# A change to a kernel

A Trainium2 kernel in Tile for eight cores. Each change is traced through the code before it is run; then its result is given, and at the end why.

## The reference

~~~python
import numpy as np
import jax
import jax.numpy as jnp
def _softmax(x, axis=-1):
    return jax.nn.softmax(x, axis=axis)
def _gelu(x):
    return jax.nn.gelu(x, approximate=True)
def _silu(x):
    return jax.nn.silu(x)
def _sigmoid(x):
    return jax.nn.sigmoid(x)
def _layernorm(x, axis=-1, eps=1e-5):
    m = jnp.mean(x, axis=axis, keepdims=True)
    v = jnp.var(x, axis=axis, keepdims=True)
    return (x - m) / jnp.sqrt(v + eps)
def _scatter_add(tgt, idx, src, axis=0):
    return tgt.at[idx].add(src)
def _segment_sum(src, seg, n):
    return jax.ops.segment_sum(src, seg, n)
kernel_name = 'mk_adj_resnorm_d2_adj_128_c4228a'
def setup_float32(seed: int = 0):
    np.random.seed(seed)
    _w = jnp.asarray
    def _rec_inputs():
        import jax
        import jax.numpy as jnp
        _gk = jax.random.key(0)
        x = -0.000929 + 1 * jax.random.normal(jax.random.fold_in(_gk, 1), (8192, 128), jnp.float32)
        _w = (1.0 + jnp.arange(8192, dtype=jnp.float32)) ** -0.5
        _w = _w / _w.mean()
        _pij = jnp.clip(0.000976562 * _w[:, None] * _w[None, :], 0.0, 1.0)
        _a = jax.random.uniform(jax.random.fold_in(_gk, 2), (8192, 8192)) < _pij
        _a = jnp.logical_or(_a, jnp.eye(8192, dtype=bool))
        _af = _a.astype(jnp.float32)
        _af = _af * jax.random.uniform(jax.random.fold_in(_gk, 3), (8192, 8192), jnp.float32, 0.05, 1)
        adj = _af
        return x, adj
    x, adj = _rec_inputs()
    def _L0_gnn_setup():
        import jax, jax.numpy as jnp
        import numpy as np
        N = 8192
        H = 128
        key = jax.random.key(0)
        k_x, k_A, k_W = jax.random.split(key, 3)
        x = jax.random.normal(k_x, (N, H), dtype=jnp.float32)
        A = jax.random.uniform(k_A, (N, N), dtype=jnp.float32)
        alpha = jnp.array([0.5], dtype=jnp.float32)
        bound = 1.0 / np.sqrt(H)
        W = jax.random.uniform(k_W, (H, H), dtype=jnp.float32, minval=-bound, maxval=bound)
        b = jnp.zeros((H,), dtype=jnp.float32)
        t = jnp.zeros((1,), dtype=jnp.float32)
        return {'t': t, 'x': x, 'A': A, 'alpha': alpha, 'W': W, 'b': b}
    _L0_gnn_all = _L0_gnn_setup()
    _L0_gnn_in = {k: v for k, v in _L0_gnn_all.items() if k in ('t', 'alpha', 'W', 'b', )}
    del _L0_gnn_all
    def _L1_gnn_setup():
        import jax, jax.numpy as jnp
        import numpy as np
        MIN_NORM = 1e-15
        PROJ_EPS = 1e-05
        C = 1.0
        def artanh(x):
            x = jnp.clip(x, -1.0 + 1e-07, 1.0 - 1e-07)
            return 0.5 * (jnp.log1p(x) - jnp.log1p(-x))
        def logmap0(p, c):
            sqrt_c = c ** 0.5
            norm = jnp.maximum(jnp.linalg.norm(p, axis=-1, keepdims=True), MIN_NORM)
            return p * (artanh(sqrt_c * norm) / (sqrt_c * norm))
        def expmap0(u, c):
            sqrt_c = c ** 0.5
            norm = jnp.maximum(jnp.linalg.norm(u, axis=-1, keepdims=True), MIN_NORM)
            return jnp.tanh(sqrt_c * norm) * u / (sqrt_c * norm)
        def proj(x, c):
            norm = jnp.maximum(jnp.linalg.norm(x, axis=-1, keepdims=True), MIN_NORM)
            maxnorm = (1.0 - PROJ_EPS) / c ** 0.5
            return jnp.where(norm > maxnorm, x / norm * maxnorm, x)
        def dense_att(x, adj, w, b):
            d = x.shape[-1]
            s_left = x @ w[:d]
            s_right = x @ w[d:]
            score = jax.nn.sigmoid(s_left[:, None] + s_right[None, :] + b[0])
            return adj * score
        key = jax.random.key(0)
        k1, k2, k3, k4 = jax.random.split(key, 4)
        n, d = (8192, 128)
        x = jax.random.normal(k1, (n, d), jnp.float32) * 0.01
        adj = (jax.random.uniform(k2, (n, n), jnp.float32) < 0.005).astype(jnp.float32)
        std = 1.0 / np.sqrt(2 * d)
        w_par = jax.random.normal(k3, (2 * d,), jnp.float32) * std
        w_chi = jax.random.normal(k4, (2 * d,), jnp.float32) * std
        b_par = jnp.zeros((1,), jnp.float32)
        b_chi = jnp.zeros((1,), jnp.float32)
        return {'x': x, 'adj': adj, 'w_par': w_par, 'b_par': b_par, 'w_chi': w_chi, 'b_chi': b_chi}
    _L1_gnn_all = _L1_gnn_setup()
    _L1_gnn_in = {k: v for k, v in _L1_gnn_all.items() if k in ('w_par', 'b_par', 'w_chi', 'b_chi', )}
    del _L1_gnn_all
    return {
        "x": x,
        "adj": adj,
        "L0_gnn_t": _L0_gnn_in["t"],
        "L0_gnn_alpha": _L0_gnn_in["alpha"],
        "L0_gnn_W": _L0_gnn_in["W"],
        "L0_gnn_b": _L0_gnn_in["b"],
        "L1_gnn_w_par": _L1_gnn_in["w_par"],
        "L1_gnn_b_par": _L1_gnn_in["b_par"],
        "L1_gnn_w_chi": _L1_gnn_in["w_chi"],
        "L1_gnn_b_chi": _L1_gnn_in["b_chi"],
    }
def reference_float32(x, adj, L0_gnn_t, L0_gnn_alpha, L0_gnn_W, L0_gnn_b, L1_gnn_w_par, L1_gnn_b_par, L1_gnn_w_chi, L1_gnn_b_chi):
    import jax
    import jax.numpy as jnp
    def _L0_gnn_ref(t, x, A, alpha, W, b):
        import jax, jax.numpy as jnp
        import numpy as np
        N = 8192
        H = 128
        a = alpha[0]
        A_prime = a * A
        diag = jnp.diagonal(A_prime) + (1.0 - a)
        A_prime = A_prime.at[jnp.arange(N), jnp.arange(N)].set(diag)
        out_degree = A_prime.sum(axis=1)
        inv_deg = jnp.where(out_degree == 0.0, 0.0, 1.0 / out_degree)
        x = inv_deg[:, None] * A_prime @ x
        x = x @ W.T + b
        return jax.nn.relu(x)
    def _L1_gnn_ref(x, adj, w_par, b_par, w_chi, b_chi):
        import jax, jax.numpy as jnp
        import numpy as np
        MIN_NORM = 1e-15
        PROJ_EPS = 1e-05
        C = 1.0
        def artanh(x):
            x = jnp.clip(x, -1.0 + 1e-07, 1.0 - 1e-07)
            return 0.5 * (jnp.log1p(x) - jnp.log1p(-x))
        def logmap0(p, c):
            sqrt_c = c ** 0.5
            norm = jnp.maximum(jnp.linalg.norm(p, axis=-1, keepdims=True), MIN_NORM)
            return p * (artanh(sqrt_c * norm) / (sqrt_c * norm))
        def expmap0(u, c):
            sqrt_c = c ** 0.5
            norm = jnp.maximum(jnp.linalg.norm(u, axis=-1, keepdims=True), MIN_NORM)
            return jnp.tanh(sqrt_c * norm) * u / (sqrt_c * norm)
        def proj(x, c):
            norm = jnp.maximum(jnp.linalg.norm(x, axis=-1, keepdims=True), MIN_NORM)
            maxnorm = (1.0 - PROJ_EPS) / c ** 0.5
            return jnp.where(norm > maxnorm, x / norm * maxnorm, x)
        def dense_att(x, adj, w, b):
            d = x.shape[-1]
            s_left = x @ w[:d]
            s_right = x @ w[d:]
            score = jax.nn.sigmoid(s_left[:, None] + s_right[None, :] + b[0])
            return adj * score
        x_tangent = logmap0(x, C)
        adj_att_par = dense_att(x_tangent, adj, w_par, b_par)
        adj_att_chi = dense_att(x_tangent, adj.T, w_chi, b_chi)
        support_t = adj_att_chi @ x_tangent + adj_att_par @ x_tangent
        return proj(expmap0(support_t, C), C)
    x = _layernorm(x + _L0_gnn_ref(L0_gnn_t, x, adj, L0_gnn_alpha, L0_gnn_W, L0_gnn_b), axis=-1)
    x = _layernorm(x + _L1_gnn_ref(x, adj, L1_gnn_w_par, L1_gnn_b_par, L1_gnn_w_chi, L1_gnn_b_chi), axis=-1)
    return x
_drawn_inputs = setup_float32
def setup_float32(seed=0):
    import zlib
    import numpy as np
    out = dict(_drawn_inputs(seed))
    spreads = {'L0_gnn_b': (0.0, 0.1)}
    factors = {'L1_gnn_w_par': 3.801, 'L1_gnn_w_chi': 4.306}
    for name, (base, spread) in spreads.items():
        noise = np.random.default_rng([zlib.crc32(name.encode()), seed]).standard_normal(out[name].shape)
        drawn = base * np.exp(spread * noise) if base else spread * noise
        out[name] = jnp.asarray(drawn.astype(out[name].dtype))
    for name, factor in factors.items():
        out[name] = (out[name] * factor).astype(out[name].dtype)
    return out
def setup_inputs():
    return {k: jnp.asarray(v).astype(jnp.bfloat16) for k, v in setup_float32(0).items()}
def reference(**inputs):
    out = reference_float32(**{k: v.astype(jnp.float32) for k, v in inputs.items()})
    return jax.tree.map(lambda v: v.astype(jnp.bfloat16), out)
~~~

## The kernel

This version passes the check below.

~~~python
from concourse import mybir, bass
from concourse.masks import make_identity
AF = mybir.ActivationFunctionType
ALU = mybir.AluOpType
BF = mybir.dt.bfloat16
F32 = mybir.dt.float32
F16 = mybir.dt.float16
N = 8192
H = 128
NC = 8
RPC = N // NC
NQ = 4
QR = RPC // NQ
QT = QR // 128
HP = H + 4
def input_shard_spec():
    return {}
def kernel(tc, ins, outs):
    nc = tc.nc
    x, adj, out = ins["x"], ins["adj"], outs[0]
    groups = [list(range(NC))]
    with (
        tc.sbuf_pool(name="const", bufs=1) as cp,
        tc.sbuf_pool(name="early", bufs=1) as early,
        tc.sbuf_pool(name="small", bufs=1) as sm,
        tc.psum_pool(name="pt", bufs=2) as pt,
        tc.psum_pool(name="pl", bufs=1) as pl,
        tc.psum_pool(name="psm", bufs=3) as psm,
        tc.psum_pool(name="psup", bufs=1) as psup,
    ):
        pid = nc.sync.partition_id()
        row0 = nc.sync.snap(pid * RPC)
        ident = cp.tile([128, 128], BF, name="ident")
        make_identity(nc, ident[:])
        AT = cp.tile([128, N // 128, RPC], BF, name="AT")
        xo = cp.tile([128, RPC // 128, H], BF, name="xo")
        every = [cp.tile([128, NC, QT, HP], BF, name=f"every{q}") for q in range(NQ)]
        scol = [cp.tile([128, NC, QT, 2], F32, name=f"scol{q}") for q in range(NQ)]
        rowp = cp.tile([128, 2, RPC], F16, name="rowp")
        x1s = cp.tile([128, RPC // 128, H], BF, name="x1s")
        al = cp.tile([128, 1], BF, name="al")
        nc.scalar.dma_start(out=al[:], in_=ins["L0_gnn_alpha"][None, :].broadcast_to([128, 1]))
        wn = cp.tile([128, 128], BF, name="wn")
        nc.scalar.dma_start(out=wn[:], in_=ins["L0_gnn_W"][:, :])
        bb = cp.tile([128, H], BF, name="bb")
        nc.scalar.dma_start(out=bb[:], in_=ins["L0_gnn_b"][None, :].broadcast_to([128, H]))
        b2 = cp.tile([128, 2], BF, name="b2")
        nc.scalar.dma_start(out=b2[:, 0:1], in_=ins["L1_gnn_b_par"][None, :].broadcast_to([128, 1]))
        nc.scalar.dma_start(out=b2[:, 1:2], in_=ins["L1_gnn_b_chi"][None, :].broadcast_to([128, 1]))
        wv = cp.tile([128, 4], BF, name="wv")
        for k, nm in enumerate(("L1_gnn_w_par", "L1_gnn_w_chi")):
            nc.scalar.dma_start(out=wv[:, k : k + 1], in_=ins[nm][0:H][:, None])
            nc.scalar.dma_start(out=wv[:, 2 + k : 3 + k], in_=ins[nm][H : 2 * H][:, None])
        alf = cp.tile([128, 2], F32, name="alf")
        nc.vector.tensor_copy(alf[:, 0:1], al[:])
        nc.vector.tensor_scalar(alf[:, 1:2], al[:], -1.0, 1.0, op0=ALU.mult, op1=ALU.add)
        b2f = cp.tile([128, 2], F32, name="b2f")
        nc.vector.tensor_copy(b2f[:], b2[:])
        wl = cp.tile([128, 2, 128], BF, name="wl")
        for k in range(2):
            nc.vector.tensor_copy(wl[:, k, :], wv[:, k : k + 1].broadcast_to([128, 128]))
        pw = psm.tile([128, 128], BF, name="pw", tag="ps")
        nc.tensor.transpose(pw[:], wn[:], ident[:])
        wt = cp.tile([128, 128], BF, name="wt")
        nc.vector.tensor_copy(wt[:], pw[:])
        pexp = cp.tile([128, 2 * QT], F32, name="pexp")
        nc.gpsimd.memset(pexp[:, 0:QT], 0.5)
        nc.gpsimd.memset(pexp[:, QT : 2 * QT], -0.5)
        zero = cp.tile([128, 512], BF, name="zero")
        nc.vector.memset(zero[:], 0.0)
        sup = psup.tile([128, RPC // 128, H], F32, name="sup")
        supf = sup[:].rearrange("p a b -> p (a b)")
        for k in range(2):
            nc.tensor.matmul(supf[:, k * 512 : (k + 1) * 512], zero[:, 0:128], zero[:], start=True, stop=False, skip_group_check=True)
        NP = 4
        PC = N // NP
        def layer0(q, ph0, xa):
            i0 = q * QR
            P = pl.tile([128, QT, 256], F32, name="P", tag="P")
            for t in range(QT):
                r0 = i0 + t * 128
                for pc in range(NP):
                    nat = ph0.tile([128, PC], BF, name="nat", tag="nat", bufs=4)
                    nc.sync.dma_start(out=nat[:], in_=adj[bass.ds(row0 + r0, 128), pc * PC : (pc + 1) * PC])
                    if q == 0 and t == 0:
                        nj = PC // 128
                        nc.sync.dma_start(
                            out=xa[:, pc * nj : (pc + 1) * nj, 0:H],
                            in_=x[pc * PC : (pc + 1) * PC, :].rearrange("(t p) c -> p t c", p=128),
                        )
                        if pc == 0:
                            nc.sync.dma_start(out=xo[:], in_=x[bass.ds(row0, RPC), :].rearrange("(t p) c -> p t c", p=128))
                    for g in range(PC // 1024):
                        tp = pt.tile([128, 8, 128], BF, name="tp", tag="tp")
                        for j in range(8):
                            c = g * 1024 + j * 128
                            nc.tensor.transpose(tp[:, j, :], nat[:, c : c + 128], ident[:])
                        jt = (pc * PC + g * 1024) // 128
                        dst = AT[:, jt : jt + 8, r0 : r0 + 128]
                        if q == 0 and (pc * PC // 1024 + g) % 3 == 2:
                            nc.scalar.copy(dst, tp[:])
                        else:
                            nc.vector.tensor_copy(dst, tp[:])
                        for j in range(8):
                            nc.tensor.matmul(
                                P[:, t, 0 : H + 1],
                                AT[:, jt + j, r0 : r0 + 128],
                                xa[:, jt + j, 0 : H + 1],
                                start=(jt + j == 0 and t == 0),
                                stop=(jt + j == N // 128 - 1),
                                skip_group_check=True,
                            )
            ti = q * QT
            xq = xo[:, ti : ti + QT, :]
            xs = sm.tile([128, QT, H], F32, name="xs")
            nc.vector.tensor_scalar(xs[:], xq, alf[:, 1:2], None, op0=ALU.mult)
            z = sm.tile([128, QT, H], BF, name="z")
            nc.vector.scalar_tensor_tensor(z[:], P[:, :, 0:H], alf[:, 0:1], xs[:], op0=ALU.mult, op1=ALU.add)
            dg = sm.tile([128, 3, QT], F32, name="dg")
            nc.vector.tensor_scalar(dg[:, 0, :], P[:, :, H : H + 1].rearrange("p t o -> p (t o)"), alf[:, 0:1], alf[:, 1:2], op0=ALU.mult, op1=ALU.add)
            nc.vector.tensor_scalar(dg[:, 1, :], dg[:, 0, :], 0.0, None, op0=ALU.is_equal)
            nc.vector.tensor_tensor(dg[:, 2, :], dg[:, 0, :], dg[:, 1, :], op=ALU.add)
            nc.vector.reciprocal(dg[:, 2, :], dg[:, 2, :])
            nc.vector.tensor_tensor(dg[:, 2, :], dg[:, 2, :], dg[:, 1, :], op=ALU.subtract)
            pz = psm.tile([128, QR], BF, name="pz", tag="ps")
            for t in range(QT):
                nc.tensor.transpose(pz[:, t * 128 : (t + 1) * 128], z[:, t, :], ident[:])
            zT = sm.tile([128, QR], BF, name="zT")
            nc.vector.tensor_copy(zT[:], pz[:])
            pu = psm.tile([128, QT, H], F32, name="pu", tag="ps")
            for t in range(QT):
                nc.tensor.matmul(pu[:, t, :], zT[:, t * 128 : (t + 1) * 128], wt[:], start=True, stop=True)
            u = sm.tile([128, QT, H], F32, name="u")
            for t in range(QT):
                nc.vector.scalar_tensor_tensor(u[:, t, :], pu[:, t, :], dg[:, 2, t : t + 1], bb[:], op0=ALU.mult, op1=ALU.add)
            y = sm.tile([128, QT, H], F32, name="y")
            nc.vector.scalar_tensor_tensor(y[:], u[:], 0.0, xq, op0=ALU.max, op1=ALU.add)
            st = sm.tile([128, QT, 6], F32, name="st")
            mv = sm.tile([128, QT, 2], F32, name="mv")
            for t in range(QT):
                nc.vector.bn_stats(out=st[:, t, :], in_=y[:, t, :])
                nc.vector.bn_aggr(out=mv[:, t, :], in_=st[:, t, :])
            pw_in = sm.tile([128, 2, QT], F32, name="pw_in")
            var = mv[:, :, 1:2].rearrange("p t o -> p (t o)")
            nc.vector.tensor_scalar(pw_in[:, 0, :], var, float(H), 0.0, op0=ALU.mult, op1=ALU.add)
            nc.vector.tensor_scalar(pw_in[:, 1, :], var, 1e-5, None, op0=ALU.add)
            pr = sm.tile([128, 2, QT], F32, name="pr")
            nc.gpsimd.tensor_tensor(pr[:].rearrange("p a t -> p (a t)"), pw_in[:].rearrange("p a t -> p (a t)"), pexp[:], op=ALU.pow)
            nr = sm.tile([128, 4, QT], F32, name="nr")
            nc.vector.tensor_tensor(nr[:, 0, :], pr[:, 0, :], pr[:, 1, :], op=ALU.mult)
            nc.vector.tensor_scalar(nr[:, 0, :], nr[:, 0, :], 1e-15, None, op0=ALU.max)
            cl = sm.tile([128, QT], F32, name="cl")
            nc.vector.tensor_scalar(cl[:], nr[:, 0, :], 1.0 - 1e-7, None, op0=ALU.min)
            lg = sm.tile([128, 2, QT], F32, name="lg")
            nc.vector.tensor_scalar(lg[:, 0, :], cl[:], 1.0, None, op0=ALU.add)
            nc.vector.tensor_scalar(lg[:, 1, :], cl[:], -1.0, 1.0, op0=ALU.mult, op1=ALU.add)
            ll = sm.tile([128, 2, QT], F32, name="ll")
            nc.scalar.activation(ll[:], lg[:], AF.Ln)
            nc.vector.tensor_tensor(nr[:, 1, :], ll[:, 0, :], ll[:, 1, :], op=ALU.subtract)
            nc.vector.reciprocal(nr[:, 2, :], nr[:, 0, :])
            nc.vector.scalar_tensor_tensor(nr[:, 3, :], nr[:, 1, :], 0.5, nr[:, 2, :], op0=ALU.mult, op1=ALU.mult)
            ser = sm.tile([128, 3, QT], F32, name="ser")
            nc.vector.tensor_tensor(ser[:, 0, :], cl[:], cl[:], op=ALU.mult)
            nc.vector.tensor_scalar(ser[:, 1, :], ser[:, 0, :], 0.2, 1.0 / 3.0, op0=ALU.mult, op1=ALU.add)
            nc.vector.tensor_tensor(ser[:, 1, :], ser[:, 1, :], ser[:, 0, :], op=ALU.mult)
            nc.vector.tensor_scalar(ser[:, 1, :], ser[:, 1, :], 1.0, None, op0=ALU.add)
            nc.vector.tensor_tensor(ser[:, 1, :], ser[:, 1, :], nr[:, 3, :], op=ALU.subtract)
            nc.vector.tensor_scalar(ser[:, 2, :], cl[:], 0.03, None, op0=ALU.is_lt)
            nc.vector.tensor_tensor(ser[:, 1, :], ser[:, 1, :], ser[:, 2, :], op=ALU.mult)
            nc.vector.tensor_tensor(nr[:, 3, :], nr[:, 3, :], ser[:, 1, :], op=ALU.add)
            sc = sm.tile([128, QT], F32, name="sc")
            nc.vector.tensor_tensor(sc[:], nr[:, 3, :], pr[:, 1, :], op=ALU.mult)
            mine = sm.tile([128, QT, HP], BF, name="mine")
            for t in range(QT):
                nc.vector.tensor_scalar(mine[:, t, 0:H], y[:, t, :], mv[:, t, 0:1], sc[:, t : t + 1], op0=ALU.subtract, op1=ALU.mult)
                nc.vector.tensor_scalar(x1s[:, ti + t, :], y[:, t, :], mv[:, t, 0:1], pr[:, 1, t : t + 1], op0=ALU.subtract, op1=ALU.mult)
            px = psm.tile([128, QR], BF, name="px", tag="ps")
            for t in range(QT):
                nc.tensor.transpose(px[:, t * 128 : (t + 1) * 128], mine[:, t, 0:H], ident[:])
            xtT = sm.tile([128, QR], BF, name="xtT")
            nc.vector.tensor_copy(xtT[:], px[:])
            pc2 = psm.tile([128, QT, 2], F32, name="pc2", tag="ps")
            for t in range(QT):
                nc.tensor.matmul(pc2[:, t, :], xtT[:, t * 128 : (t + 1) * 128], wv[:, 2:4], start=True, stop=True)
            nc.vector.tensor_copy(mine[:, :, H : H + 2], pc2[:])
            nc.vector.tensor_tensor(mine[:, :, H + 2 : H + 4], pc2[:], mine[:, :, H : H + 2], op=ALU.subtract)
            prow = psm.tile([128, 2, QR], F32, name="prow", tag="ps")
            for k in range(2):
                nc.tensor.matmul(prow[:, k, :], wl[:, k, :], xtT[:], start=True, stop=True)
            for k in range(2):
                nc.vector.tensor_scalar(rowp[:, k, i0 : i0 + QR], prow[:, k, :], b2f[:, k : k + 1], None, op0=ALU.add)
            with tc.collective(replica_groups=groups, shared_outs=[every[q][:]], sems=1) as cc:
                (recv,) = cc.sems
                inc = cc.remote_dma_broadcast_einops(every[q][:], mine[:], remote_sem=recv, repeat="R p t f -> S p R t f")
                cc.wait_inc(recv, inc, acquire=[every[q][:]])
            nc.vector.tensor_tensor(scol[q][:], every[q][:, :, :, H : H + 2], every[q][:, :, :, H + 2 : H + 4], op=ALU.add)
        def job(qj, i0, i1, pool, tg, sb, cb):
            n = i1 - i0
            ev = every[qj]
            for R in range(NC):
                for t0 in range(0, QT, tg):
                    j0 = R * RPC + qj * QR + t0 * 128
                    ch = pool.tile([128, tg, n], BF, name="ch", tag="ch", bufs=cb)
                    nc.sync.dma_start(
                        out=ch[:],
                        in_=adj[j0 : j0 + tg * 128, bass.ds(row0 + i0, n)].rearrange("(t p) c -> p t c", p=128),
                    )
                    jt = j0 // 128
                    for k in range(2):
                        S = pool.tile([128, tg, n], BF, name="S", tag="S", bufs=sb)
                        for t in range(tg):
                            bias = scol[qj][:, R, t0 + t, k : k + 1]
                            nc.scalar.activation(S[:, t, :], rowp[:, k, i0:i1], AF.Sigmoid, bias=bias)
                        a = AT[:, jt : jt + tg, i0:i1] if k == 0 else ch[:]
                        nc.vector.tensor_tensor(S[:], S[:], a, op=ALU.mult)
                        for t in range(tg):
                            for ib in range(i0 // 128, i1 // 128):
                                c = ib * 128 - i0
                                nc.tensor.matmul(sup[:, ib, :], S[:, t, c : c + 128], ev[:, R, t0 + t, 0:H], start=False, stop=False, skip_group_check=True)
        def finish(q, pool):
            fin = pool.tile([128, NC, QT, H], BF, name="fin", tag="fin", bufs=2)
            ti = q * QT
            us = sm.tile([128, QT, H], F32, name="us")
            nc.vector.tensor_copy(us[:], sup[:, ti : ti + QT, :])
            st = sm.tile([128, QT, 6], F32, name="fst")
            mv = sm.tile([128, QT, 2], F32, name="fmv")
            for t in range(QT):
                nc.vector.bn_stats(out=st[:, t, :], in_=us[:, t, :])
                nc.vector.bn_aggr(out=mv[:, t, :], in_=st[:, t, :])
            n2 = sm.tile([128, 4, QT], F32, name="n2")
            mean = mv[:, :, 0:1].rearrange("p t o -> p (t o)")
            var = mv[:, :, 1:2].rearrange("p t o -> p (t o)")
            nc.vector.tensor_tensor(n2[:, 0, :], mean, mean, op=ALU.mult)
            nc.vector.tensor_tensor(n2[:, 0, :], n2[:, 0, :], var, op=ALU.add)
            nc.vector.tensor_scalar(n2[:, 0, :], n2[:, 0, :], float(H), 1e-30, op0=ALU.mult, op1=ALU.max)
            nc.gpsimd.tensor_tensor(n2[:, 1, :], n2[:, 0, :], pexp[:, 0:QT], op=ALU.pow)
            nc.scalar.activation(n2[:, 2, :], n2[:, 1, :], AF.Tanh)
            nc.vector.reciprocal(n2[:, 3, :], n2[:, 1, :])
            nc.vector.scalar_tensor_tensor(n2[:, 3, :], n2[:, 2, :], 1.0 - 1e-5, n2[:, 3, :], op0=ALU.min, op1=ALU.mult)
            y = sm.tile([128, QT, H], F32, name="fy")
            for t in range(QT):
                nc.vector.scalar_tensor_tensor(y[:, t, :], us[:, t, :], n2[:, 3, t : t + 1], x1s[:, ti + t, :], op0=ALU.mult, op1=ALU.add)
            st2 = sm.tile([128, QT, 6], F32, name="fst2")
            mv2 = sm.tile([128, QT, 2], F32, name="fmv2")
            for t in range(QT):
                nc.vector.bn_stats(out=st2[:, t, :], in_=y[:, t, :])
                nc.vector.bn_aggr(out=mv2[:, t, :], in_=st2[:, t, :])
            rs = sm.tile([128, 2, QT], F32, name="frs")
            nc.vector.tensor_scalar(rs[:, 0, :], mv2[:, :, 1:2].rearrange("p t o -> p (t o)"), 1e-5, None, op0=ALU.add)
            nc.gpsimd.tensor_tensor(rs[:, 1, :], rs[:, 0, :], pexp[:, QT : 2 * QT], op=ALU.pow)
            om = sm.tile([128, QT, H], BF, name="om")
            for t in range(QT):
                nc.vector.tensor_scalar(om[:, t, :], y[:, t, :], mv2[:, t, 0:1], rs[:, 1, t : t + 1], op0=ALU.subtract, op1=ALU.mult)
            with tc.collective(replica_groups=groups, shared_outs=[fin[:]], sems=1) as cc:
                (recv,) = cc.sems
                inc = cc.remote_dma_broadcast_einops(fin[:], om[:], remote_sem=recv, repeat="R p t f -> S p R t f")
                cc.wait_inc(recv, inc, acquire=[fin[:]])
            dst = out[:, :].rearrange("(r q t p) f -> q t p r f", r=NC, q=NQ, t=QT, p=128)
            for t in range(QT):
                nc.sync.dma_start(out=dst[q, t], in_=fin[:, :, t, :])
        with tc.sbuf_pool(name="ph0", bufs=1) as ph0:
            xa = ph0.tile([128, N // 128, H + 2], BF, name="xa")
            nc.gpsimd.memset(xa[:, :, H : H + 2], 1.0)
            for q in range(NQ):
                layer0(q, ph0, xa)
        job(0, 0, QR, early, 2, 3, 2)
        job(1, 0, 2 * QR, early, 2, 3, 2)
        job(2, 0, 3 * QR, early, 1, 3, 2)
        with tc.sbuf_pool(name="late", bufs=1, reuse_waits="tile") as late:
            job(3, 0, RPC, late, 1, 6, 6)
            finish(0, late)
            for q in range(NQ - 1):
                job(q, (q + 1) * QR, RPC, late, 1, 6, 6)
                finish(q + 1, late)
~~~

## The check

Each version is built for the chip and then run in the instruction-level simulator with its race detector on. The run must end, and the outputs must be finite and agree with the reference within bounds. A version can fail by a data race, a semaphore race, a deadlock, NaN or inf, wrong values, a read of memory that it has not written, or a refusal by the build. The simulator fills memory that was never written with NaN and refuses most reads of bytes that still belong to an earlier tile. Tile gives a tile its slot at its first write; tiles of one tag take their slots in the order in which the code first writes them, while other ready work may be reordered; a deadlock over slots is found when the kernel is built. The race detector takes semaphore waits and drains, with what follows from them, as order. Queue order serves between TensorE's matmuls and transposes, except in the row-tile case below; on another engine it does not order a compute instruction's write after an earlier compute instruction's read, whatever the distance. It also counts as data races, when nothing orders them, two engines on one PSUM bank and 32-partition quadrant, reads included; two matmuls from different row tiles of one tiling mode into one bank and quadrant; and two Pool instructions in which different Q7 cores both read or both write the same 16 partitions, the cores being counted from each operand's start partition. A wait on an engine's compute instruction covers its earlier compute instructions. Most reads of SBUF or PSUM bytes last written under another tensor's name are refused, padding included.

## Change 1, to the kernel above

~~~diff
--- before.py
+++ after.py
@@ -13,6 +13,7 @@
 QR = RPC // NQ
 QT = QR // 128
 HP = H + 4
+XP = 2 * H + 2
 def input_shard_spec():
     return {}
 def kernel(tc, ins, outs):
@@ -33,147 +34,164 @@
         ident = cp.tile([128, 128], BF, name="ident")
         make_identity(nc, ident[:])
         AT = cp.tile([128, N // 128, RPC], BF, name="AT")
-        xo = cp.tile([128, RPC // 128, H], BF, name="xo")
+        xo = cp.tile([128, NQ, QT, H], BF, name="xo")
         every = [cp.tile([128, NC, QT, HP], BF, name=f"every{q}") for q in range(NQ)]
         scol = [cp.tile([128, NC, QT, 2], F32, name=f"scol{q}") for q in range(NQ)]
         rowp = cp.tile([128, 2, RPC], F16, name="rowp")
         x1s = cp.tile([128, RPC // 128, H], BF, name="x1s")
         al = cp.tile([128, 1], BF, name="al")
-        nc.scalar.dma_start(out=al[:], in_=ins["L0_gnn_alpha"][None, :].broadcast_to([128, 1]))
         wn = cp.tile([128, 128], BF, name="wn")
-        nc.scalar.dma_start(out=wn[:], in_=ins["L0_gnn_W"][:, :])
         bb = cp.tile([128, H], BF, name="bb")
-        nc.scalar.dma_start(out=bb[:], in_=ins["L0_gnn_b"][None, :].broadcast_to([128, H]))
         b2 = cp.tile([128, 2], BF, name="b2")
-        nc.scalar.dma_start(out=b2[:, 0:1], in_=ins["L1_gnn_b_par"][None, :].broadcast_to([128, 1]))
-        nc.scalar.dma_start(out=b2[:, 1:2], in_=ins["L1_gnn_b_chi"][None, :].broadcast_to([128, 1]))
         wv = cp.tile([128, 4], BF, name="wv")
+        nc.gpsimd.dma_start(out=wn[:], in_=ins["L0_gnn_W"][:, :])
+        nc.gpsimd.dma_start(out=al[:], in_=ins["L0_gnn_alpha"][None, :].broadcast_to([128, 1]))
+        nc.gpsimd.dma_start(out=bb[:], in_=ins["L0_gnn_b"][None, :].broadcast_to([128, H]))
+        nc.gpsimd.dma_start(out=b2[:, 0:1], in_=ins["L1_gnn_b_par"][None, :].broadcast_to([128, 1]))
+        nc.gpsimd.dma_start(out=b2[:, 1:2], in_=ins["L1_gnn_b_chi"][None, :].broadcast_to([128, 1]))
         for k, nm in enumerate(("L1_gnn_w_par", "L1_gnn_w_chi")):
-            nc.scalar.dma_start(out=wv[:, k : k + 1], in_=ins[nm][0:H][:, None])
-            nc.scalar.dma_start(out=wv[:, 2 + k : 3 + k], in_=ins[nm][H : 2 * H][:, None])
+            nc.gpsimd.dma_start(out=wv[:, k : k + 1], in_=ins[nm][0:H][:, None])
+            nc.gpsimd.dma_start(out=wv[:, 2 + k : 3 + k], in_=ins[nm][H : 2 * H][:, None])
         alf = cp.tile([128, 2], F32, name="alf")
-        nc.vector.tensor_copy(alf[:, 0:1], al[:])
-        nc.vector.tensor_scalar(alf[:, 1:2], al[:], -1.0, 1.0, op0=ALU.mult, op1=ALU.add)
         b2f = cp.tile([128, 2], F32, name="b2f")
-        nc.vector.tensor_copy(b2f[:], b2[:])
         wl = cp.tile([128, 2, 128], BF, name="wl")
-        for k in range(2):
-            nc.vector.tensor_copy(wl[:, k, :], wv[:, k : k + 1].broadcast_to([128, 128]))
-        pw = psm.tile([128, 128], BF, name="pw", tag="ps")
-        nc.tensor.transpose(pw[:], wn[:], ident[:])
         wt = cp.tile([128, 128], BF, name="wt")
-        nc.vector.tensor_copy(wt[:], pw[:])
         pexp = cp.tile([128, 2 * QT], F32, name="pexp")
-        nc.gpsimd.memset(pexp[:, 0:QT], 0.5)
-        nc.gpsimd.memset(pexp[:, QT : 2 * QT], -0.5)
+        nc.gpsimd.memset(pexp[:], -0.5)
+        pexh = cp.tile([128, QT], F32, name="pexh")
+        nc.gpsimd.memset(pexh[:], 0.5)
         zero = cp.tile([128, 512], BF, name="zero")
         nc.vector.memset(zero[:], 0.0)
         sup = psup.tile([128, RPC // 128, H], F32, name="sup")
         supf = sup[:].rearrange("p a b -> p (a b)")
         for k in range(2):
             nc.tensor.matmul(supf[:, k * 512 : (k + 1) * 512], zero[:, 0:128], zero[:], start=True, stop=False, skip_group_check=True)
+        def constants():
+            nc.vector.tensor_copy(alf[:, 0:1], al[:])
+            nc.vector.tensor_scalar(alf[:, 1:2], al[:], -1.0, 1.0, op0=ALU.mult, op1=ALU.add)
+            nc.vector.tensor_copy(b2f[:], b2[:])
+            for k in range(2):
+                nc.vector.tensor_copy(wl[:, k, :], wv[:, k : k + 1].broadcast_to([128, 128]))
+            pw = psm.tile([128, 128], BF, name="pw", tag="ps")
+            nc.tensor.transpose(pw[:], wn[:], ident[:])
+            nc.vector.tensor_copy(wt[:], pw[:])
         NP = 4
         PC = N // NP
-        def layer0(q, ph0, xa):
+        def load_rows(q, t, pc, ph0):
+            nat = ph0.tile([128, PC], BF, name="nat", tag="nat", bufs=4)
+            src = adj[bass.ds(row0 + q * QR, QR), pc * PC : (pc + 1) * PC]
+            nc.sync.dma_start(out=nat[:], in_=src.rearrange("(p t) c -> t p c", t=QT)[t])
+            return nat
+        def load_x(xa, pc):
+            nk = PC // QR
+            nc.sync.dma_start(
+                out=xa[:, pc * nk : (pc + 1) * nk, 1 : 1 + 2 * H],
+                in_=x[pc * PC : (pc + 1) * PC, :].rearrange("(k p t) c -> p k (t c)", p=128, t=QT),
+            )
+        def layer0(q, ph0, xa, on_act, hook):
             i0 = q * QR
             P = pl.tile([128, QT, 256], F32, name="P", tag="P")
+            n = 0
             for t in range(QT):
                 r0 = i0 + t * 128
                 for pc in range(NP):
-                    nat = ph0.tile([128, PC], BF, name="nat", tag="nat", bufs=4)
-                    nc.sync.dma_start(out=nat[:], in_=adj[bass.ds(row0 + r0, 128), pc * PC : (pc + 1) * PC])
+                    nat = load_rows(q, t, pc, ph0)
                     if q == 0 and t == 0:
-                        nj = PC // 128
-                        nc.sync.dma_start(
-                            out=xa[:, pc * nj : (pc + 1) * nj, 0:H],
-                            in_=x[pc * PC : (pc + 1) * PC, :].rearrange("(t p) c -> p t c", p=128),
-                        )
-                        if pc == 0:
-                            nc.sync.dma_start(out=xo[:], in_=x[bass.ds(row0, RPC), :].rearrange("(t p) c -> p t c", p=128))
-                    for g in range(PC // 1024):
+                        load_x(xa, pc)
+                    for g in range(PC // RPC):
                         tp = pt.tile([128, 8, 128], BF, name="tp", tag="tp")
                         for j in range(8):
-                            c = g * 1024 + j * 128
-                            nc.tensor.transpose(tp[:, j, :], nat[:, c : c + 128], ident[:])
-                        jt = (pc * PC + g * 1024) // 128
+                            c = g * RPC + (j // 2) * QR + j % 2
+                            nc.tensor.transpose(tp[:, j, :], nat[:, c : c + QR - 1 : 2], ident[:])
+                        jt = (pc * PC) // 128 + g * 8
                         dst = AT[:, jt : jt + 8, r0 : r0 + 128]
-                        if q == 0 and (pc * PC // 1024 + g) % 3 == 2:
+                        if on_act(n):
                             nc.scalar.copy(dst, tp[:])
                         else:
                             nc.vector.tensor_copy(dst, tp[:])
+                        n += 1
                         for j in range(8):
+                            k, o = (jt + j) // 2, j % 2
                             nc.tensor.matmul(
-                                P[:, t, 0 : H + 1],
+                                P[:, t, o : o + H + 1],
                                 AT[:, jt + j, r0 : r0 + 128],
-                                xa[:, jt + j, 0 : H + 1],
+                                xa[:, k, o * (H + 1) : (o + 1) * (H + 1)],
                                 start=(jt + j == 0 and t == 0),
                                 stop=(jt + j == N // 128 - 1),
                                 skip_group_check=True,
                             )
+                    hook(t * NP + pc)
+            with tc.high_priority(offset=400):
+                chain0(q, P)
+        def chain0(q, P):
+            i0 = q * QR
             ti = q * QT
-            xq = xo[:, ti : ti + QT, :]
+            xq = xo[:, q, :, :]
             xs = sm.tile([128, QT, H], F32, name="xs")
             nc.vector.tensor_scalar(xs[:], xq, alf[:, 1:2], None, op0=ALU.mult)
             z = sm.tile([128, QT, H], BF, name="z")
-            nc.vector.scalar_tensor_tensor(z[:], P[:, :, 0:H], alf[:, 0:1], xs[:], op0=ALU.mult, op1=ALU.add)
-            dg = sm.tile([128, 3, QT], F32, name="dg")
-            nc.vector.tensor_scalar(dg[:, 0, :], P[:, :, H : H + 1].rearrange("p t o -> p (t o)"), alf[:, 0:1], alf[:, 1:2], op0=ALU.mult, op1=ALU.add)
-            nc.vector.tensor_scalar(dg[:, 1, :], dg[:, 0, :], 0.0, None, op0=ALU.is_equal)
-            nc.vector.tensor_tensor(dg[:, 2, :], dg[:, 0, :], dg[:, 1, :], op=ALU.add)
-            nc.vector.reciprocal(dg[:, 2, :], dg[:, 2, :])
-            nc.vector.tensor_tensor(dg[:, 2, :], dg[:, 2, :], dg[:, 1, :], op=ALU.subtract)
+            nc.vector.scalar_tensor_tensor(z[:], P[:, :, 1 : H + 1], alf[:, 0:1], xs[:], op0=ALU.mult, op1=ALU.add)
             pz = psm.tile([128, QR], BF, name="pz", tag="ps")
             for t in range(QT):
                 nc.tensor.transpose(pz[:, t * 128 : (t + 1) * 128], z[:, t, :], ident[:])
+            dg = sm.tile([128, 4, QT], F32, name="dg")
+            rs = sm.tile([128, QT, 2], F32, name="rs")
+            nc.vector.tensor_copy(rs[:], P[:, :, 0 : H + 2 : H + 1])
+            nc.vector.tensor_tensor(dg[:, 0, :], rs[:, :, 0], rs[:, :, 1], op=ALU.add)
             zT = sm.tile([128, QR], BF, name="zT")
             nc.vector.tensor_copy(zT[:], pz[:])
+            nc.vector.tensor_scalar(dg[:, 0, :], dg[:, 0, :], alf[:, 0:1], alf[:, 1:2], op0=ALU.mult, op1=ALU.add)
             pu = psm.tile([128, QT, H], F32, name="pu", tag="ps")
             for t in range(QT):
                 nc.tensor.matmul(pu[:, t, :], zT[:, t * 128 : (t + 1) * 128], wt[:], start=True, stop=True)
+            nc.vector.tensor_scalar(dg[:, 1, :], dg[:, 0, :], 0.0, None, op0=ALU.is_equal)
+            nc.vector.scalar_tensor_tensor(dg[:, 2, :], dg[:, 0, :], 0.0, dg[:, 0, :], op0=ALU.is_equal, op1=ALU.add)
+            nc.vector.reciprocal(dg[:, 2, :], dg[:, 2, :])
+            nc.vector.tensor_tensor(dg[:, 3, :], dg[:, 2, :], dg[:, 1, :], op=ALU.subtract)
             u = sm.tile([128, QT, H], F32, name="u")
             for t in range(QT):
-                nc.vector.scalar_tensor_tensor(u[:, t, :], pu[:, t, :], dg[:, 2, t : t + 1], bb[:], op0=ALU.mult, op1=ALU.add)
+                nc.vector.scalar_tensor_tensor(u[:, t, :], pu[:, t, :], dg[:, 3, t : t + 1], bb[:], op0=ALU.mult, op1=ALU.add)
             y = sm.tile([128, QT, H], F32, name="y")
-            nc.vector.scalar_tensor_tensor(y[:], u[:], 0.0, xq, op0=ALU.max, op1=ALU.add)
             st = sm.tile([128, QT, 6], F32, name="st")
             mv = sm.tile([128, QT, 2], F32, name="mv")
             for t in range(QT):
+                nc.vector.scalar_tensor_tensor(y[:, t, :], u[:, t, :], 0.0, xq[:, t, :], op0=ALU.max, op1=ALU.add)
+            for t in range(QT):
                 nc.vector.bn_stats(out=st[:, t, :], in_=y[:, t, :])
+            for t in range(QT):
                 nc.vector.bn_aggr(out=mv[:, t, :], in_=st[:, t, :])
             pw_in = sm.tile([128, 2, QT], F32, name="pw_in")
             var = mv[:, :, 1:2].rearrange("p t o -> p (t o)")
-            nc.vector.tensor_scalar(pw_in[:, 0, :], var, float(H), 0.0, op0=ALU.mult, op1=ALU.add)
+            nc.vector.tensor_scalar(pw_in[:, 0, :], var, float(H), 1e-30, op0=ALU.mult, op1=ALU.max)
             nc.vector.tensor_scalar(pw_in[:, 1, :], var, 1e-5, None, op0=ALU.add)
             pr = sm.tile([128, 2, QT], F32, name="pr")
             nc.gpsimd.tensor_tensor(pr[:].rearrange("p a t -> p (a t)"), pw_in[:].rearrange("p a t -> p (a t)"), pexp[:], op=ALU.pow)
-            nr = sm.tile([128, 4, QT], F32, name="nr")
-            nc.vector.tensor_tensor(nr[:, 0, :], pr[:, 0, :], pr[:, 1, :], op=ALU.mult)
-            nc.vector.tensor_scalar(nr[:, 0, :], nr[:, 0, :], 1e-15, None, op0=ALU.max)
+            nr = sm.tile([128, 3, QT], F32, name="nr")
             cl = sm.tile([128, QT], F32, name="cl")
-            nc.vector.tensor_scalar(cl[:], nr[:, 0, :], 1.0 - 1e-7, None, op0=ALU.min)
-            lg = sm.tile([128, 2, QT], F32, name="lg")
-            nc.vector.tensor_scalar(lg[:, 0, :], cl[:], 1.0, None, op0=ALU.add)
-            nc.vector.tensor_scalar(lg[:, 1, :], cl[:], -1.0, 1.0, op0=ALU.mult, op1=ALU.add)
+            nc.vector.tensor_tensor(nr[:, 0, :], pw_in[:, 0, :], pr[:, 0, :], op=ALU.mult)
+            nc.vector.tensor_tensor(nr[:, 1, :], nr[:, 0, :], pr[:, 1, :], op=ALU.mult)
+            nc.vector.tensor_scalar(cl[:], nr[:, 1, :], 1e-15, 1.0 - 1e-7, op0=ALU.max, op1=ALU.min)
             ll = sm.tile([128, 2, QT], F32, name="ll")
-            nc.scalar.activation(ll[:], lg[:], AF.Ln)
-            nc.vector.tensor_tensor(nr[:, 1, :], ll[:, 0, :], ll[:, 1, :], op=ALU.subtract)
-            nc.vector.reciprocal(nr[:, 2, :], nr[:, 0, :])
-            nc.vector.scalar_tensor_tensor(nr[:, 3, :], nr[:, 1, :], 0.5, nr[:, 2, :], op0=ALU.mult, op1=ALU.mult)
+            nc.scalar.activation(ll[:, 0, :], cl[:], AF.Ln, bias=1.0, scale=1.0)
+            nc.scalar.activation(ll[:, 1, :], cl[:], AF.Ln, bias=1.0, scale=-1.0)
+            for t in range(QT):
+                nc.vector.tensor_scalar(x1s[:, ti + t, :], y[:, t, :], mv[:, t, 0:1], pr[:, 1, t : t + 1], op0=ALU.subtract, op1=ALU.mult)
             ser = sm.tile([128, 3, QT], F32, name="ser")
+            msk = sm.tile([128, QT], mybir.dt.uint32, name="msk")
+            nc.vector.tensor_scalar(msk[:], cl[:], 0.03, None, op0=ALU.is_lt)
             nc.vector.tensor_tensor(ser[:, 0, :], cl[:], cl[:], op=ALU.mult)
             nc.vector.tensor_scalar(ser[:, 1, :], ser[:, 0, :], 0.2, 1.0 / 3.0, op0=ALU.mult, op1=ALU.add)
             nc.vector.tensor_tensor(ser[:, 1, :], ser[:, 1, :], ser[:, 0, :], op=ALU.mult)
-            nc.vector.tensor_scalar(ser[:, 1, :], ser[:, 1, :], 1.0, None, op0=ALU.add)
-            nc.vector.tensor_tensor(ser[:, 1, :], ser[:, 1, :], nr[:, 3, :], op=ALU.subtract)
-            nc.vector.tensor_scalar(ser[:, 2, :], cl[:], 0.03, None, op0=ALU.is_lt)
-            nc.vector.tensor_tensor(ser[:, 1, :], ser[:, 1, :], ser[:, 2, :], op=ALU.mult)
-            nc.vector.tensor_tensor(nr[:, 3, :], nr[:, 3, :], ser[:, 1, :], op=ALU.add)
+            nc.vector.scalar_tensor_tensor(ser[:, 2, :], ser[:, 1, :], 1.0, pr[:, 1, :], op0=ALU.add, op1=ALU.mult)
+            gh = sm.tile([128, QT], F32, name="gh")
+            nc.vector.tensor_scalar(gh[:], pr[:, 0, :], 0.5, None, op0=ALU.mult)
             sc = sm.tile([128, QT], F32, name="sc")
-            nc.vector.tensor_tensor(sc[:], nr[:, 3, :], pr[:, 1, :], op=ALU.mult)
+            for t in range(QT):
+                nc.vector.tensor_scalar(sc[:, t : t + 1], ll[:, 0, t : t + 1], ll[:, 1, t : t + 1], gh[:, t : t + 1], op0=ALU.subtract, op1=ALU.mult)
+            nc.vector.copy_predicated(sc[:], msk[:], ser[:, 2, :])
             mine = sm.tile([128, QT, HP], BF, name="mine")
             for t in range(QT):
                 nc.vector.tensor_scalar(mine[:, t, 0:H], y[:, t, :], mv[:, t, 0:1], sc[:, t : t + 1], op0=ALU.subtract, op1=ALU.mult)
-                nc.vector.tensor_scalar(x1s[:, ti + t, :], y[:, t, :], mv[:, t, 0:1], pr[:, 1, t : t + 1], op0=ALU.subtract, op1=ALU.mult)
             px = psm.tile([128, QR], BF, name="px", tag="ps")
             for t in range(QT):
                 nc.tensor.transpose(px[:, t * 128 : (t + 1) * 128], mine[:, t, 0:H], ident[:])
@@ -188,44 +206,52 @@
             for k in range(2):
                 nc.tensor.matmul(prow[:, k, :], wl[:, k, :], xtT[:], start=True, stop=True)
             for k in range(2):
-                nc.vector.tensor_scalar(rowp[:, k, i0 : i0 + QR], prow[:, k, :], b2f[:, k : k + 1], None, op0=ALU.add)
+                dst = rowp[:, k, i0 : i0 + QR]
+                src = prow[:, k, :]
+                if k == 1:
+                    dst = dst.rearrange("p (c t) -> p t c", t=QT)
+                    src = src.rearrange("p (t c) -> p t c", t=QT)
+                nc.vector.tensor_scalar(dst, src, b2f[:, k : k + 1], None, op0=ALU.add)
             with tc.collective(replica_groups=groups, shared_outs=[every[q][:]], sems=1) as cc:
                 (recv,) = cc.sems
                 inc = cc.remote_dma_broadcast_einops(every[q][:], mine[:], remote_sem=recv, repeat="R p t f -> S p R t f")
                 cc.wait_inc(recv, inc, acquire=[every[q][:]])
             nc.vector.tensor_tensor(scol[q][:], every[q][:, :, :, H : H + 2], every[q][:, :, :, H + 2 : H + 4], op=ALU.add)
-        def job(qj, i0, i1, pool, tg, sb, cb):
-            n = i1 - i0
+        def load_cols(qj, R, i0, i1, ch):
+            j0 = R * RPC + qj * QR
+            nc.sync.dma_start(
+                out=ch,
+                in_=adj[j0 : j0 + QR, bass.ds(row0 + i0, i1 - i0)].rearrange("(p t) c -> p t c", t=QT),
+            )
+        def job(qj, i0, i1, cols, scores):
             ev = every[qj]
             for R in range(NC):
-                for t0 in range(0, QT, tg):
-                    j0 = R * RPC + qj * QR + t0 * 128
-                    ch = pool.tile([128, tg, n], BF, name="ch", tag="ch", bufs=cb)
-                    nc.sync.dma_start(
-                        out=ch[:],
-                        in_=adj[j0 : j0 + tg * 128, bass.ds(row0 + i0, n)].rearrange("(t p) c -> p t c", p=128),
-                    )
-                    jt = j0 // 128
-                    for k in range(2):
-                        S = pool.tile([128, tg, n], BF, name="S", tag="S", bufs=sb)
+                chs = cols(R)
+                jt = R * 8 + qj * QT
+                for k in range(2):
+                    S, tg = scores(R, k)
+                    for t0 in range(0, QT, tg):
+                        s = S[t0 // tg]
                         for t in range(tg):
-                            bias = scol[qj][:, R, t0 + t, k : k + 1]
-                            nc.scalar.activation(S[:, t, :], rowp[:, k, i0:i1], AF.Sigmoid, bias=bias)
-                        a = AT[:, jt : jt + tg, i0:i1] if k == 0 else ch[:]
-                        nc.vector.tensor_tensor(S[:], S[:], a, op=ALU.mult)
+                            nc.scalar.activation(s[:, t, :], rowp[:, k, i0:i1], AF.Sigmoid, bias=scol[qj][:, R, t0 + t, k : k + 1])
+                        a = AT[:, jt + t0 : jt + t0 + tg, i0:i1] if k == 0 else chs[:, t0 : t0 + tg, :]
+                        nc.vector.tensor_tensor(s, s, a, op=ALU.mult)
                         for t in range(tg):
                             for ib in range(i0 // 128, i1 // 128):
                                 c = ib * 128 - i0
-                                nc.tensor.matmul(sup[:, ib, :], S[:, t, c : c + 128], ev[:, R, t0 + t, 0:H], start=False, stop=False, skip_group_check=True)
+                                lhsT = s[:, t, c : c + 128]
+                                if k == 1:
+                                    c = (ib // QT) * QR - i0 + ib % QT
+                                    lhsT = s[:, t, c : c + QR - 1 : QT]
+                                nc.tensor.matmul(sup[:, ib, :], lhsT, ev[:, R, t0 + t, 0:H], start=False, stop=False, skip_group_check=True)
         def finish(q, pool):
             fin = pool.tile([128, NC, QT, H], BF, name="fin", tag="fin", bufs=2)
             ti = q * QT
-            us = sm.tile([128, QT, H], F32, name="us")
-            nc.vector.tensor_copy(us[:], sup[:, ti : ti + QT, :])
             st = sm.tile([128, QT, 6], F32, name="fst")
             mv = sm.tile([128, QT, 2], F32, name="fmv")
             for t in range(QT):
-                nc.vector.bn_stats(out=st[:, t, :], in_=us[:, t, :])
+                nc.vector.bn_stats(out=st[:, t, :], in_=sup[:, ti + t, :])
+            for t in range(QT):
                 nc.vector.bn_aggr(out=mv[:, t, :], in_=st[:, t, :])
             n2 = sm.tile([128, 4, QT], F32, name="n2")
             mean = mv[:, :, 0:1].rearrange("p t o -> p (t o)")
@@ -233,21 +259,22 @@
             nc.vector.tensor_tensor(n2[:, 0, :], mean, mean, op=ALU.mult)
             nc.vector.tensor_tensor(n2[:, 0, :], n2[:, 0, :], var, op=ALU.add)
             nc.vector.tensor_scalar(n2[:, 0, :], n2[:, 0, :], float(H), 1e-30, op0=ALU.mult, op1=ALU.max)
-            nc.gpsimd.tensor_tensor(n2[:, 1, :], n2[:, 0, :], pexp[:, 0:QT], op=ALU.pow)
+            nc.gpsimd.tensor_tensor(n2[:, 1, :], n2[:, 0, :], pexh[:], op=ALU.pow)
             nc.scalar.activation(n2[:, 2, :], n2[:, 1, :], AF.Tanh)
             nc.vector.reciprocal(n2[:, 3, :], n2[:, 1, :])
             nc.vector.scalar_tensor_tensor(n2[:, 3, :], n2[:, 2, :], 1.0 - 1e-5, n2[:, 3, :], op0=ALU.min, op1=ALU.mult)
             y = sm.tile([128, QT, H], F32, name="fy")
             for t in range(QT):
-                nc.vector.scalar_tensor_tensor(y[:, t, :], us[:, t, :], n2[:, 3, t : t + 1], x1s[:, ti + t, :], op0=ALU.mult, op1=ALU.add)
+                nc.vector.scalar_tensor_tensor(y[:, t, :], sup[:, ti + t, :], n2[:, 3, t : t + 1], x1s[:, ti + t, :], op0=ALU.mult, op1=ALU.add)
             st2 = sm.tile([128, QT, 6], F32, name="fst2")
             mv2 = sm.tile([128, QT, 2], F32, name="fmv2")
             for t in range(QT):
                 nc.vector.bn_stats(out=st2[:, t, :], in_=y[:, t, :])
+            for t in range(QT):
                 nc.vector.bn_aggr(out=mv2[:, t, :], in_=st2[:, t, :])
             rs = sm.tile([128, 2, QT], F32, name="frs")
             nc.vector.tensor_scalar(rs[:, 0, :], mv2[:, :, 1:2].rearrange("p t o -> p (t o)"), 1e-5, None, op0=ALU.add)
-            nc.gpsimd.tensor_tensor(rs[:, 1, :], rs[:, 0, :], pexp[:, QT : 2 * QT], op=ALU.pow)
+            nc.gpsimd.tensor_tensor(rs[:, 1, :], rs[:, 0, :], pexp[:, 0:QT], op=ALU.pow)
             om = sm.tile([128, QT, H], BF, name="om")
             for t in range(QT):
                 nc.vector.tensor_scalar(om[:, t, :], y[:, t, :], mv2[:, t, 0:1], rs[:, 1, t : t + 1], op0=ALU.subtract, op1=ALU.mult)
@@ -255,20 +282,69 @@
                 (recv,) = cc.sems
                 inc = cc.remote_dma_broadcast_einops(fin[:], om[:], remote_sem=recv, repeat="R p t f -> S p R t f")
                 cc.wait_inc(recv, inc, acquire=[fin[:]])
-            dst = out[:, :].rearrange("(r q t p) f -> q t p r f", r=NC, q=NQ, t=QT, p=128)
-            for t in range(QT):
-                nc.sync.dma_start(out=dst[q, t], in_=fin[:, :, t, :])
+            dst = out[:, :].rearrange("(r q p t) f -> q p r (t f)", r=NC, q=NQ, t=QT, p=128)
+            nc.sync.dma_start(out=dst[q], in_=fin[:].rearrange("p r t f -> p r (t f)"))
+        def at_scratch(lo, cnt):
+            return AT[:, lo : lo + cnt, (NQ - 1) * QR : NQ * QR]
+        ch0 = [at_scratch(2 * R, 2) for R in range(NC)]
+        ch1 = [at_scratch(16 + 4 * R, 4).rearrange("p (t h) c -> p t h c", t=2) for R in range(NC)]
+        def cols0(R):
+            return ch0[R]
+        def scores0(R, k):
+            lo = 48 + 2 * ((2 * R + k) % 8)
+            return [at_scratch(lo, 2)], 2
+        def job1(qj):
+            ev = every[qj]
+            for R in range(NC):
+                jt = R * 8 + qj * QT
+                for k in range(2):
+                    for t in range(QT):
+                        lo = 48 + 2 * ((4 * R + 2 * k + t) % 8)
+                        s = at_scratch(lo, 2)
+                        nc.scalar.activation(s, rowp[:, k, 0 : 2 * QR].rearrange("p (h c) -> p h c", h=2), AF.Sigmoid, bias=scol[qj][:, R, t, k : k + 1])
+                        a = AT[:, jt + t, 0 : 2 * QR].rearrange("p (h c) -> p h c", h=2) if k == 0 else ch1[R][:, t]
+                        nc.vector.tensor_tensor(s, s, a, op=ALU.mult)
+                        for ib in range(4):
+                            lhsT = s[:, ib // 2, (ib % 2) * 128 : (ib % 2 + 1) * 128] if k == 0 else s[:, ib // 2, ib % 2 : QR : QT]
+                            nc.tensor.matmul(sup[:, ib, :], lhsT, ev[:, R, t, 0:H], start=False, stop=False, skip_group_check=True)
+        def load1(R):
+            j0 = R * RPC + QR
+            for t in range(QT):
+                nc.sync.dma_start(
+                    out=ch1[R][:, t],
+                    in_=adj[j0 : j0 + QR, bass.ds(row0, 2 * QR)].rearrange("(p t) (h c) -> t p h c", t=QT, h=2)[t],
+                )
+        def pool_job(qj, i0, i1, pool, tg, sb, cb):
+            n = i1 - i0
+            def cols(R):
+                ch = pool.tile([128, QT, n], BF, name="ch", tag="ch", bufs=cb)
+                load_cols(qj, R, i0, i1, ch[:])
+                return ch
+            def scores(R, k):
+                return [pool.tile([128, tg, n], BF, name="S", tag="S", bufs=sb)[:] for _ in range(QT // tg)], tg
+            job(qj, i0, i1, cols, scores)
+        none = lambda n: None
         with tc.sbuf_pool(name="ph0", bufs=1) as ph0:
-            xa = ph0.tile([128, N // 128, H + 2], BF, name="xa")
-            nc.gpsimd.memset(xa[:, :, H : H + 2], 1.0)
-            for q in range(NQ):
-                layer0(q, ph0, xa)
-        job(0, 0, QR, early, 2, 3, 2)
-        job(1, 0, 2 * QR, early, 2, 3, 2)
-        job(2, 0, 3 * QR, early, 1, 3, 2)
+            xa = ph0.tile([128, N // QR, XP], BF, name="xa")
+            nc.gpsimd.memset(xa[:, :, 0 : XP : XP - 1], 1.0)
+            def hook0(n):
+                if n == 3:
+                    nc.sync.dma_start(out=xo[:], in_=x[bass.ds(row0, RPC), :].rearrange("(q p t) c -> p q t c", p=128, t=QT))
+                    constants()
+            def hook1(n):
+                load_cols(0, n, 0, QR, ch0[n])
+            def hook2(n):
+                load1(n)
+            layer0(0, ph0, xa, lambda n: n % 5 in (1, 3), hook0)
+            layer0(1, ph0, xa, lambda n: n < 10 or n % 3 == 1, hook1)
+            job(0, 0, QR, cols0, scores0)
+            layer0(2, ph0, xa, lambda n: False, hook2)
+            job1(1)
+            layer0(3, ph0, xa, lambda n: False, none)
+        pool_job(2, 0, 3 * QR, early, 1, 3, 2)
         with tc.sbuf_pool(name="late", bufs=1, reuse_waits="tile") as late:
-            job(3, 0, RPC, late, 1, 6, 6)
+            pool_job(3, 0, RPC, late, 1, 6, 3)
             finish(0, late)
             for q in range(NQ - 1):
-                job(q, (q + 1) * QR, RPC, late, 1, 6, 6)
+                pool_job(q, (q + 1) * QR, RPC, late, 1, 6, 3)
                 finish(q + 1, late)
~~~

### Trace

1. The hunks in order.
 - `XP = 258`; `xo` becomes [128, NQ, QT, H].
 - Constant loads move from the scalar to the gpsimd queue. `pexp` becomes all -0.5, and `pexh` (0.5) is new.
 - `constants()` holds the casts, `wl`, and the `pw` transpose (tag "ps").
 - `load_rows`, `load_x` and `layer0` use rows 2p+t, strided transposes, and matmuls into P columns o:o+129. Hooks are added.
 - `chain0` runs under `high_priority`, with new tiles `rs`, `msk`, `gh`, Ln with bias and scale, and `copy_predicated`.
 - `rowp[:, 1]` is stored in natural order. `load_cols` and `job` use (p t) rows and stride-2 lhsT for k=1.
 - `finish` drops `us` and stores with one DMA.
 - AT columns 768..1023 serve as scratch (`ch0`, `ch1`, scores). `job1` and `pool_job` are new. `early` and `late` tag sizes change.

2. Are the P columns right? `xa` is [1, x row 2p (128), x row 2p+1 (128), 1]. With o=0, rhs is columns 0..128 and the output is P 0..128: the sum in 0, the product in 1..128. With o=1, rhs is 129..257 and the output is P 1..129: the product in 1..128, the sum in 129. The ones come from `xa[:, :, 0 : XP : XP - 1]`, which is indices 0 and 257. The DMA fills `1 : 1 + 2 * H`, disjoint from them.

3. Do the written bits hold? P is 2*256*4 = 2048 bytes, one bank. Only j=0, t=0 has start, which clears the whole bank and writes 0..128. The j=1 matmul adds on 1..128 and overwrites 129, whose bit is clear. For t=1, columns 256..384 begin clear, then 385. The Trainium skill's PSUM page describes exactly this: a matmul without first_mm overwrites clear columns and adds on set ones. The read `P[:, :, 0 : H + 2 : H + 1]` takes 0 and 129, both written.

4. Column pairing. For pc=0, g=0, j=3, c = 256+1 and the slice 257:512:2 has 128 entries, columns 256+2p+1, stored in AT block 3. The matmul takes k=1, o=1, so x row 256+2p+1. The last case, pc=3, g=1, j=7, has c = 1024+768+1 = 1793 and end 2048, in bounds of nat; block 63, k=31, o=1. `nk = 2048//256 = 8`, so pc=3 fills xa 24..31. These agree.

5. Row pairing. Nat t holds rows q*256+2p+t; `xo` uses "(q p t)" likewise; z, u, y and mine carry [p, t]. The output "(r q p t) f" matches. For finish, `sup[:, ib]` must be [p] with t = ib%2. For k=0, AT columns are already in (t p) order and rowp[:, 0] is too. For k=1, `ch` columns are natural and rowp[:, 1] is scattered c*2+t from t*128+c. The lhsT for ib=5, i0=256 has c = 2*256-256+1 = 257, slice 257:512:2, which is 128 natural columns 512+2p+1. That agrees. On the j side, `ch` row j0+2p+t meets `ev[:, R, t]` and AT block R*8+2qj+t, whose column is (4R+qj)*256+2p+t. All three name one j.

6. Is the sc formula still right? pr0 = (128 var)^-0.5; nr0 = 128var*pr0 = the norm; nr1 = nr0*pr1. Formerly sc was 0.5*(l0-l1)/(norm*pr1)*pr1 = 0.5*(l0-l1)*pr0, which `gh` gives, through two F32 pointer scalars of one dtype. Ln at scale -1, bias 1 with cl = 1-1.19e-7 gives ln(1.19e-7), finite. The predicate cl < 0.03 is false for norms near 11.3, so `copy_predicated` leaves `sc` alone; its series branch (1+c²/3+c⁴/5)*pr1 is also correct. `sc` is fully written before it.

7. The degree: dg2 = (d==0)+d, reciprocal, minus (d==0), so zero gives 0. `finish` takes `pexh` for +0.5 and `pexp[:, 0:QT]` for -0.5; both are memset.

8. Do first reads have writers? alf, wl, wt and b2f are first read in `chain0(0)`; `constants()` is called by `hook0` at n=3 (t=0, pc=3), before it. `xo` is loaded there too. `pw` takes the first "ps" slot, ahead of pz, so slot order follows code order. No chain needs more than three "ps" tiles alive: pz dies at zT, pu at u, px at xtT.

9. Does the AT scratch collide? ch0: blocks 0..15; ch1: 16+4R..+4, last 44..47; scores: 48..63. All lie in columns 768..1023, which belong to q=3. `hook1` fills ch0 in layer0(1), `hook2` fills ch1 in layer0(2), `job(0…)` and `job1` read columns 0..255 and 0..511 of AT plus scratch, and layer0(3) follows in code order. Score reuse at R+4 (job 0) or R+2 (job1) rewrites bytes the PE read; all of this goes through one tile, AT, whose accesses are tracked as RAW, WAR and WAW. The overwrite by layer0(3) also becomes an ordinary WAR. It closes, because nothing bypasses the tile's name.

10. job1 shapes: s is [128, 2, 256], Sigmoid input "p (h c)" the same, a the same. For k=1, ib=3: `s[:, 1, 1:256:2]`, 128 columns, natural 256+2p+1. ch1 is split t,h, and load1's source [t] is p h c; the shapes match.

11. Coverage of (qj, i-block): qj=0 gets 0 and later 1..3; qj=1 gets 0..1 and later 2..3; qj=2 gets 0..2 then 3; qj=3 gets all. finish(q) follows its last contribution.

12. Space, in bytes per partition. const: AT 131072, xo 2048, every 16896, scol 512, rowp 4096, x1s 2048, the rest 2784, total 159456. early: ch 3072*2 + S 1536*3 = 10752. small: about 7392 with 32-byte padding. ph0: xa 16512 + nat 16384 = 32896. Total 210496, under about 212,800. late: 12288+12288+8192 = 32768, no larger than ph0. The removed `us` pays for the growth. PSUM: 2+1+3+2 = 8 banks.

13. Slots: `scores` makes two S tiles at once with bufs=3 or 6; each gets a slot at its first write, in order, and S0's readers do not wait on S1. ch has bufs 2 or 3, one per R. No cycle is visible.

14. `finish` reads sup directly on VectorE while later jobs target the same bank; both are accesses to one PSUM tensor, where same-bank pairs of two engines are serialized. Each such instruction has one PSUM tensor input; y's other input x1s is SBUF.

15. Operands: GpSimd touches only SBUF; the DMA start at xa element 1 is bf16 aligned; the stride-2 stationary operand is within FWL's step range; the P start at column 1 is 4-byte aligned. How `high_priority` treats the collective inside it is not shown; the order of collectives is the same on all cores.

16. Weighing: no fault was found. The riskiest new access is the AT scratch overwritten by layer0(3), closed by `at_scratch` slicing the same tracked tile AT, with `job1(1)` before `layer0(3, …)`. The remaining doubt is the builder's handling of the priority block. The forecast is a pass.

Verdict before the run: it passes the check (chance of passing: 82 in 100).

### Result

The version passed the check.

## Why change 1 passed

A near version gave wrong values:

~~~text
AssertionError: relative error 7.916541e-02 > 2e-2
assert 0.07916540544692294 < 0.02
~~~

From that version to this one:

~~~diff
--- before.py
+++ after.py
@@ -207,5 +207,10 @@
                 nc.tensor.matmul(prow[:, k, :], wl[:, k, :], xtT[:], start=True, stop=True)
             for k in range(2):
-                nc.vector.tensor_scalar(rowp[:, k, i0 : i0 + QR], prow[:, k, :], b2f[:, k : k + 1], None, op0=ALU.add)
+                dst = rowp[:, k, i0 : i0 + QR]
+                src = prow[:, k, :]
+                if k == 1:
+                    dst = dst.rearrange("p (c t) -> p t c", t=QT)
+                    src = src.rearrange("p (t c) -> p t c", t=QT)
+                nc.vector.tensor_scalar(dst, src, b2f[:, k : k + 1], None, op0=ALU.add)
             with tc.collective(replica_groups=groups, shared_outs=[every[q][:]], sems=1) as cc:
                 (recv,) = cc.sems
@@ -235,5 +240,9 @@
                             for ib in range(i0 // 128, i1 // 128):
                                 c = ib * 128 - i0
-                                nc.tensor.matmul(sup[:, ib, :], s[:, t, c : c + 128], ev[:, R, t0 + t, 0:H], start=False, stop=False, skip_group_check=True)
+                                lhsT = s[:, t, c : c + 128]
+                                if k == 1:
+                                    c = (ib // QT) * QR - i0 + ib % QT
+                                    lhsT = s[:, t, c : c + QR - 1 : QT]
+                                nc.tensor.matmul(sup[:, ib, :], lhsT, ev[:, R, t0 + t, 0:H], start=False, stop=False, skip_group_check=True)
         def finish(q, pool):
             fin = pool.tile([128, NC, QT, H], BF, name="fin", tag="fin", bufs=2)
@@ -297,5 +306,6 @@
                         nc.vector.tensor_tensor(s, s, a, op=ALU.mult)
                         for ib in range(4):
-                            nc.tensor.matmul(sup[:, ib, :], s[:, ib // 2, (ib % 2) * 128 : (ib % 2 + 1) * 128], ev[:, R, t, 0:H], start=False, stop=False, skip_group_check=True)
+                            lhsT = s[:, ib // 2, (ib % 2) * 128 : (ib % 2 + 1) * 128] if k == 0 else s[:, ib // 2, ib % 2 : QR : QT]
+                            nc.tensor.matmul(sup[:, ib, :], lhsT, ev[:, R, t, 0:H], start=False, stop=False, skip_group_check=True)
         def load1(R):
             j0 = R * RPC + QR
~~~

The near version breaks in the row order of the k=1 half. Within a quarter of QR rows, `load_rows` puts row 2p+t at lane p of block t, so `xtT`, `prow` and AT columns run in (t p) order. `load_cols` and `load1`, however, bring adjacency columns in natural order. For k=0 both factors are in (t p) order. For k=1 the score must first match `chs` and the product must then be reordered.

Two sets of lines do this. `dst.rearrange("p (c t) -> p t c", t=QT)` stores `rowp[:, 1]` naturally, so `tensor_tensor(s, s, a, ...)` multiplies score and edge of one row. `s[:, t, c : c + QR - 1 : QT]`, and `ib % 2 : QR : QT` in `job1`, then take rows of one parity, so `sup[:, ib, :]` lane p is row 2p + ib%2 of quarter ib//2, as `x1s` and the output layout expect.

The near version lacks exactly these. Position 1 of its `rowp[:, 1]` is row 2, while column 1 of `chs` is row 1, and its contiguous lhsT for ib=0 sends natural columns 0..127 to lanes that stand for rows 0, 2, ..., 254. Nothing is out of bounds or unordered, so the run ends finite with relative error 7.916541e-02 against 2e-2. The rule is index agreement in the code itself.

On a chip. No chip run of this version is shown, and a pass in the simulator leaves that open.

The trace in hindsight. The forecast was right. Step 5 decided it: it followed the k=1 path through the scatter "c*2+t from t*128+c" and the slice 257:512:2 to natural columns 512+2p+1; step 10 did the same for `job1`. The space total, 159456 + 10752 + 7392 + 32896 = 210496 bytes, recounts. The pass settles for the simulator the doubt of step 15 about the collective inside `high_priority`, which was left as a guess, and the slot order of step 13 and AT scratch order of step 9.

To carry over. When a load changes which row sits on which lane, check every elementwise product for one order in both factors, and every matmul's stationary slice for the order the accumulator's rows expect, separately for each branch such as k=0 and k=1.
